# A change to a kernel

A Trainium2 kernel in raw Bass. Each change is traced through the code before it is run; then its result is given, and at the end why.

## The inputs

From the reference program:

~~~python
kernel_name = 'mk_recurrent_d1_jaxref_r8_89405d'
_drawn_inputs = setup_inputs
def setup_inputs(seed: int=0):
    np.random.seed(seed)
    _w = jnp.asarray
    def _L0_attn_setup():
        import jax, jax.numpy as jnp
        import numpy as np
        D = 128
        H = 16
        DH = D // H
        key = jax.random.key(seed)
        ks = jax.random.split(key, 7)
        s = 0.02
        return {'z': jax.random.normal(ks[0], (8, 128, D), dtype=jnp.float32), 'ln_w': jnp.ones((D,), dtype=jnp.float32), 'ln_b': jnp.zeros((D,), dtype=jnp.float32), 'W_qkv': jax.random.normal(ks[1], (D, 3 * D), dtype=jnp.float32) * s, 'b_qkv': jnp.zeros((3 * D,), dtype=jnp.float32), 'W_proj': jax.random.normal(ks[2], (D, D), dtype=jnp.float32) * s, 'b_proj': jnp.zeros((D,), dtype=jnp.float32)}
    _L0_attn_in = _L0_attn_setup()
    def _L0_ffn_setup():
        import jax, jax.numpy as jnp
        import numpy as np
        from jax import lax
        D = 128
        H = 512
        E = 8
        TOPK = 2
        key = jax.random.key(seed)
        ks = jax.random.split(key, 7)
        s = 0.02
        return {'x': jax.random.normal(ks[0], (2, 256, D), dtype=jnp.float32), 'W1': jax.random.normal(ks[1], (E, D, H), dtype=jnp.float32) * s, 'b1': jnp.zeros((E, H), dtype=jnp.float32), 'W2': jax.random.normal(ks[2], (E, H, D), dtype=jnp.float32) * s, 'b2': jnp.zeros((E, D), dtype=jnp.float32), 'Wr': jax.random.normal(ks[3], (D, E), dtype=jnp.float32) * s, 'br': jnp.zeros((E,), dtype=jnp.float32)}
    _L0_ffn_in = _L0_ffn_setup()
    _d = {'L0_attn_z': _L0_attn_in['z'], 'L0_attn_ln_w': _L0_attn_in['ln_w'], 'L0_attn_ln_b': _L0_attn_in['ln_b'], 'L0_attn_W_qkv': _L0_attn_in['W_qkv'], 'L0_attn_b_qkv': _L0_attn_in['b_qkv'], 'L0_attn_W_proj': _L0_attn_in['W_proj'], 'L0_attn_b_proj': _L0_attn_in['b_proj'], 'L0_ffn_W1': _L0_ffn_in['W1'], 'L0_ffn_b1': _L0_ffn_in['b1'], 'L0_ffn_W2': _L0_ffn_in['W2'], 'L0_ffn_b2': _L0_ffn_in['b2'], 'L0_ffn_Wr': _L0_ffn_in['Wr'], 'L0_ffn_br': _L0_ffn_in['br']}
    _x0 = _d['L0_attn_z']
    _d['L0_attn_z'] = jax.random.normal(jax.random.fold_in(jax.random.key(seed), 1), (4, 1024, 128), dtype=_x0.dtype)
    del _x0
    return _d
def setup_inputs(seed=0):
    import zlib
    import numpy as np
    out = dict(_drawn_inputs(seed))
    spreads = {'L0_attn_ln_w': (1.0, 0.6),
     'L0_attn_ln_b': (0.0, 0.8),
     'L0_attn_b_qkv': (0.0, 0.8),
     'L0_attn_b_proj': (0.0, 0.8),
     'L0_ffn_b1': (0.0, 0.8),
     'L0_ffn_b2': (0.0, 0.1),
     'L0_ffn_br': (0.0, 0.1)}
    factors = {'L0_attn_W_qkv': 8.0, 'L0_attn_W_proj': 8.0, 'L0_ffn_W1': 2.961, 'L0_ffn_W2': 2.671}
    for name, (base, spread) in spreads.items():
        noise = np.random.default_rng([zlib.crc32(name.encode()), seed]).standard_normal(out[name].shape)
        drawn = base * np.exp(spread * noise) if base else spread * noise
        out[name] = jnp.asarray(drawn.astype(out[name].dtype))
    for name, factor in factors.items():
        out[name] = (out[name] * factor).astype(out[name].dtype)
    return out
~~~

## The kernel

This version passes the check below. Parts that the changes do not touch are left out, as marked.

~~~python
from contextlib import ExitStack
import concourse.bass as bass
from concourse import mybir
ALU = mybir.AluOpType
ACT = mybir.ActivationFunctionType
AX = mybir.AxisListType
F32 = mybir.dt.float32
F32R = mybir.dt.float32r
BF16 = mybir.dt.bfloat16
I32 = mybir.dt.int32
P = 128
TG = 512
TT = TG // P
# ... lines 14 to 22 left out
class Chain:
    def __init__(self, eng, sem):
        self.eng, self.sem, self.n = eng, sem, 0
    def mark(self, ins):
        self.n += 1
        ins.then_inc(self.sem, 1)
# ... lines 29 to 39 left out
def attention_and_experts(nc, x, ln_w, ln_b, w_qkv, b_qkv, w_proj, b_proj, w1, b1, w2, b2, w_r, b_r, out):
    B, N, D = x.shape
    E, _, HID = w1.shape
    H = 16
    DH = D // H
    SCALE = float(DH) ** -0.5
    NG = B * N // TG
    HC = HID // P
    HT = E * HC
    KT = N // P
# ... lines 50 to 53 left out
    PAIRS = B * H // 2
    PB = H // 2
    QROWS = DH * SLOTS
    SROWS = QROWS + PARTS
    VR = DH + 1
# ... lines 59 to 66 left out
    assert D == P and N % TG == 0 and N // TG == 2 and HID % P == 0 and SROWS <= HALF
    x_g = x.rearrange("b (g t p) d -> (b g) p t d", p=P, t=TT)
    out_g = out.rearrange("b (g t p) d -> (b g) p t d", p=P, t=TT)
    q_dram = nc.dram_tensor("q_rows_dram", (B, D, SLOTS, N), BF16, kind="Internal").ap()
    k_dram = nc.dram_tensor("k_rows_dram", (B, D, SLOTS, N), BF16, kind="Internal").ap()
    w_dram = nc.dram_tensor("expert_w_dram", (NG, TT, E, P), F32, kind="Internal").ap()
    r_dram = nc.dram_tensor("rden_dram", (PAIRS, 2 * 2, TG), F32, kind="Internal").ap()
    m_dram = nc.dram_tensor("neg_max_dram", (PAIRS, NM, P), BF16, kind="Internal").ap()
    with ExitStack() as ctx:
# ... lines 76 to 79 left out
        xh = sb("xn_t_hi", [P, NG, TG], F32R)
        xl = sb("xn_t_lo", [P, NG, TG], F32R)
        ffn = sb("ffn_t", [P, NG, TG])
        v_sb = sb("v_sb", [P, B * KT, H, VR])
# ... lines 84 to 89 left out
        cols = sb("cols", [P, 64])
# ... lines 91 to 95 left out
        fs = lambda name, shape, dt=F32: sb(name, shape, dt, ffn_ctx)
        w1h = fs("w1_hi", [P, E, HID], F32R)
        w1l = fs("w1_lo", [P, E, HID], F32R)
        w2h = fs("w2_hi", [P, E, SC * D], F32R)
        w2l = fs("w2_lo", [P, E, SC * D], F32R)
        w2f = fs("w2_full", [P, E, D])
        wbc = fs("expert_w_bc", [P, WBR, TG])
        hh = fs("h_hi", [P, HR, TG], F32R)
        hl = fs("h_lo", [P, HR, TG], F32R)
        h32 = fs("h_split", [P, FR, TG])
        hf = fs("h_full", [P, 2, TG])
        prod = fs("prod", [P, 2, TG])
        acc = fs("acc", [P, TG])
        xz = fs("xz", [P, TT, D])
        xnT = fs("xn_t", [P, TG])
# ... lines 111 to 118 stand in the diff
        mv = fs("mean_var", [P, TT, 2])
        nwt = fs("newton", [P, 7, TT])
        guess = fs("guess", [P, TT], I32)
        lg = fs("logits", [P, TT, E])
        top = fs("top8", [P, TT, 8])
        rt = fs("router", [P, 6, TT, E])
        rs = fs("router_sum", [P, 2, TT])
        wT = xnT[0:TT * E, 0:P]
        gt = qkf[:, 0, :]
        rows = acc[0:48, 0:P]
        ffn_ctx.close()
        w_raw = ffn
        v_raw = v_sb[:, KT:, :, :].rearrange("p t h r -> p (t h r)")
        att_ctx = ExitStack()
        ats = lambda name, shape, dt=F32: sb(name, shape, dt, att_ctx)
        p_sb = ats("p_ring", [P, PR, 2, 2, TG])
        wp_sb = ats("wp_sb", [P, D])
        o_sb = ats("o_sb", [P, 2, TG])
        heads = ats("heads_t", [P, NG, TG])
        rden_t = ats("rden_t", [P, 2, 2, TG])
        den = ats("den", [P, 2, 2 * 2 * TG // P])
        rden = ats("rden", [P, 2, 2 * 2 * TG // P])
        wp_last = ats("wp_last", [2 * DH, D])
        rden_last = ats("rden_last", [P, 2, 2, TT])
        msa = ats("msa", [P, 2, TT, 2 * DH])
        msaT = ats("msa_t", [2 * DH, 2, TG])
        y = ats("y", [P, NG, TG])
        x_out = ats("x_out", [P, NG, TT, D])
        att_ctx.close()
# ... lines 148 to 153 stand in the diff
        early_bank = [bank[6], bank[7]]
        MAXES = [(p, t, c) for p in range(PAIRS) for t in range(NT) for c in range(2)]
        EARLY_PAIRS = 10
        EARLY = EARLY_PAIRS * 4 * NT
        BLOCKS = PAIRS * KT
        MAX_FROM = 2
        MAX_BLOCKS = BLOCKS - 2 * KT
        RING = []
        ring_at = {}
        ALL_SINGLES = [m + (hh,) for m in MAXES for hh in (1, 0)]
        SINGLES = ALL_SINGLES[EARLY:]
# ... lines 165 to 206 left out
        C_LNW, C_LNB, C_BQ, C_BK, C_BP = (HT + E + i for i in range(5))
        NROW = HT + E + 5
        BESIDE = NG - NG // B
        def col(i):
            return cols[:, i:i + 1]
        sems = {}
        def S(name):
            if name not in sems:
                sems[name] = sem("s_" + name)
            return sems[name]
        s_wbc = [sem(f"s_wbc{e}") for e in range(E)]
        def wait(eng, name, it, per, k):
            if isinstance(it, int):
                if it * per + k > 0:
                    eng.wait_ge(S(name), it * per + k)
            else:
                eng.wait_ge(S(name), it * per + k)
        def raw_slot(n):
            return n if n < RAW + RAW_V else n - RAW - RAW_V
        def raw(n):
            k = raw_slot(n)
            return w_raw[:, k, :] if k < RAW else v_raw[:, (k - RAW) * TG:(k - RAW + 1) * TG]
        def weights_lo(eng, n):
# ... lines 230 to 232 left out
            w = HID if n % 2 == 0 else SC * D
            eng.tensor_tensor(lo[:, e, :], raw(n)[:, 0:w], hi[:, e, :].bitcast(F32), ALU.subtract)\
                .then_inc(S("w_lo"), 1)
        def G(t, g):
            return t[:, g, :] if isinstance(g, int) else t[:, bass.ds(g, 1), :].rearrange("p a t -> p (a t)")
# ... lines 238 to 273 left out
        def expert_phase(experts, pre, first=None, extra=None):
            full = range(HT)
            extra = extra or {}
            for g in range(NG):
                now = {k: steps for k, steps in experts(g).items() if g or k not in AHEAD.values()}
# ... lines 279 to 286 left out
        def sp_weight(sp, n):
# ... lines 288 to 290 left out
            dst = raw(n)
            if n % 2 == 0:
                sp.dma_start(dst, w1[e, :, :]).then_inc(S(f"w_raw{slot}"), 16)
            else:
                sp.dma_start(dst[:, 0:SC * D].rearrange("p (c d) -> p c d", c=SC),
                             w2[e, 0:SC * P, :].rearrange("(c p) d -> p c d", p=P)).then_inc(S(f"w_raw{slot}"), 16)
        def sp_load_x(sp, g):
            wait(sp, "t2", g, 1, 0)
            src = x_g[g] if isinstance(g, int) else x_g[bass.ds(g, 1)].rearrange("a p t d -> (a p) t d")
            sp.dma_start(xz[:, :, :], src).then_inc(S("x"), 16)
        def sp_store_w(sp, g):
            wait(sp, "wT", g, 1, 1)
            dst = w_dram[g] if isinstance(g, int) else w_dram[bass.ds(g, 1)].rearrange("a t e p -> (a t) e p")
            sp.dma_start(dst.rearrange("t e p -> (t e) p"), wT).then_inc(S("w_st"), 16)
        def sp_store_qk(sp, g):
            b, half = g // 2, g % 2
            tokens = slice(half * TG, (half + 1) * TG) if isinstance(g, int) else bass.ds(half * TG, TG)
            def batch(t):
                return t[b] if isinstance(g, int) else t[bass.ds(b, 1)].rearrange("a r i t -> (a r) i t")
            wait(sp, "qp", g, 2, 1)
            dst = batch(q_dram)[:, :, tokens]
            sp.dma_start(dst[:, 0:3, :], qkp[:, 0, :, :]).then_inc(S("qp_st"), 16)
            sp.dma_start(dst[:, 3:5, :], qkp[:, 0, 0:2, :]).then_inc(S("qp_st"), 16)
            sp.dma_start(dst[:, 5:6, :], qkp[:, 0, 0:1, :]).then_inc(S("qp_st"), 16)
            wait(sp, "qp", g, 2, 2)
            dst = batch(k_dram)[:, :, tokens]
            sp.dma_start(dst[:, 0:2, :], qkp[:, 1, 0:2, :]).then_inc(S("qp_st"), 16)
            sp.dma_start(dst[:, 2:4, :], qkp[:, 1, 0:2, :]).then_inc(S("qp_st"), 16)
            sp.dma_start(dst[:, 4:6, :], qkp[:, 1, 0:3:2, :]).then_inc(S("qp_st"), 16)
        def sp_wbc(sp, g, e):
# ... lines 321 to 323 left out
            src = w_dram[g, :, e, :] if isinstance(g, int) else \
                w_dram[bass.ds(g, 1), :, e, :].rearrange("a t p -> (a t) p")
            sp.dma_start(wbc[:, e % WBR, :].rearrange("p (t c) -> p t c", t=TT), src.partition_broadcast(P))\
                .then_inc(s_wbc[e], 16)
        def sp_rows(sp, p, q_to, k_to, name):
            b, slot = p // PB, p % 2
            for hh in range(2):
                h = 2 * (p % PB) + hh
                rows = slice(HALF * hh, HALF * hh + QROWS)
                for t, to in ((q_dram, q_to[rows, slot, :]),
                              (k_dram, k_to[rows, slot, hh, :] if k_to is k_m else k_to[rows, slot, :])):
                    rows_of = t[b].rearrange("(h d) s t -> h (d s) t", d=DH)[h]
# ... lines 336 to 346 left out
        def sp_heads(sp, p):
            b, slot = p // PB, p % 2
            sp.wait_ge(S("oe"), p + 1)
            for hh in range(2):
                h = 2 * (p % PB) + hh
                for a in range(2):
                    at = VC * (2 * hh + a)
                    sp.dma_start(heads[DH * h:DH * (h + 1), 2 * b + a, :], o_sb[at:at + DH, slot, :])\
                        .then_inc(S(f"o_st{slot}"), 16)
            n = TG // den.shape[2]
            for t in range(4):
                sp.dma_start(den[t * n:(t + 1) * n, slot, :],
                             o_sb[VC * t + DH:VC * t + VR, slot, :].rearrange("a (n k) -> a n k", n=n))\
# ... lines 360 to 365 left out
        def sp_rden_in(sp, p):
# ... lines 367 to 370 left out
            for hh in range(2):
                h = 2 * (p % PB) + hh
                for a in range(2):
                    sp.dma_start(rden_t[DH * h:DH * (h + 1), b % 2, a, :],
                                 r_dram[p, 2 * hh + a, :].partition_broadcast(DH)).then_inc(S(f"r_ld{b}"), 16)
# ... lines 376 to 379 left out
        def sp_score_rows(sp, p):
            if p > 1:
                sp.wait_ge(S("S"), 2 * KT * (p - 1))
            sp_rows(sp, p, q_s, k_s, "st")
        @block.sync
        def _(sp):
            sp_load_x(sp, 0)
            for r0, r1, src in ((0, HT, b1.rearrange("e (c p) -> (e c) p", p=P)), (HT, HT + E, b2),
                                (C_LNW, C_LNW + 1, ln_w.rearrange("(a p) -> a p", a=1)),
                                (C_LNB, C_LNB + 1, ln_b.rearrange("(a p) -> a p", a=1)),
                                (C_BQ, C_BQ + 2, b_qkv[0:2 * D].rearrange("(a p) -> a p", p=P)),
# ... lines 391 to 403 stand in the diff
            sp_load_x(sp, 1)
            def spread_w(g, es=range(E)):
                for e in es:
                    sp_wbc(sp, g, e)
            for n in range(RAW + RAW_V, 2 * E):
                sp_weight(sp, n)
            sp_store_w(sp, 0)
            spread_w(0, range(WBR))
            sp_store_qk(sp, 0)
            spread_w(0, range(WBR, E))
            for g in range(1, NG):
# ... lines 415 to 441 left out
            sp.dma_start(wp_last[:, :], w_proj[D - 2 * DH:D, :]).then_inc(S("wp"), 16)
# ... lines 443 to 471 left out
        def _(pool):
# ... lines 473 to 478 left out
            def pre(g):
                def rest(w):
                    def step():
                        wait(pool, ("qf", "kf")[w], g, 1, 1)
                        pool.tensor_tensor(qkf[:, w, :], qkf[:, w, :], qkp[:, w, 0, :], ALU.subtract)\
                            .then_inc(S("r1"), 1)
                    return step
                def third(w):
                    def step():
                        wait(pool, "p1", g, 2, w + 1)
# ... lines 489 to 496 stand in the diff
                if p > 1:
                    pool.wait_ge(S("mT"), p - 1)
                r = nm[:, slot, :, :]
                part = [nmp[:, slot, :, i, :] for i in range(PARTS)]
                ch.mark(pool.tensor_copy(part[0], r))
                ch.sync()
                ch.mark(pool.tensor_tensor(r, r, part[0], ALU.subtract))
                ch.sync()
                ch.mark(pool.tensor_copy(part[1], r))
                ch.end()
                pool.tensor_tensor(part[2], r, part[1], ALU.subtract).then_inc(S("nmp"), 1)
            def newton(g, k):
                def step():
                    if g == 0 and k == 1:
                        return
                    y, hv, a = (nwt[:, i, :] for i in (1 if k == 1 else 4, 2, 3))
                    wait(pool, "guess", g, 2, k)
                    for n in range(NEWTON):
                        ch.mark(pool.tensor_tensor(a, y, y, ALU.mult))
                        ch.sync()
                        ch.mark(pool.tensor_tensor(a, a, hv, ALU.mult))
                        ch.sync()
                        ch.mark(pool.tensor_scalar(a, a, 1.5, None, ALU.add))
                        if n < NEWTON - 1:
                            ch.sync()
                            ch.mark(pool.tensor_tensor(y, y, a, ALU.mult))
                            ch.sync()
                    if k == 1:
                        ch.sync()
                        ch.mark(pool.tensor_tensor(y, y, a, ALU.mult))
                        ch.end()
                        pool.tensor_tensor(nwt[:, 5, :], nwt[:, 6, :], y, ALU.mult).then_inc(S("nwt"), 1)
                    else:
                        ch.end()
                        pool.tensor_tensor(y, y, a, ALU.mult).then_inc(S("nwt"), 1)
                return step
            def experts(g):
                def add(e):
                    def step():
# ... lines 536 to 538 left out
                        pool.tensor_tensor(acc[:, :], acc[:, :], prod[:, e % 2, :], ALU.add).then_inc(S("acc"), 1)
# ... lines 540 to 550 left out
                plan = {4 * e + 8: [add(e)] for e in range(1, E - 1)}
# ... lines 552 to 560 left out
            def value_ones():
                pool.wait_ge(S("w_lo"), 2 * E)
                pool.memset(v_sb[:, :, :, DH:VR], 1.0).then_inc(S("v_ones"), 1)
            def normalise_heads(b):
                last = b == B - 1
                rows = slice(0, D - 2 * DH) if last else slice(0, D)
# ... lines 567 to 569 left out
                for a in range(2):
                    g = 2 * b + a
                    pool.tensor_tensor(heads[rows, g, :], heads[rows, g, :], rden_t[rows, b % 2, a, :], ALU.mult)\
# ... lines 573 to 582 left out
            for p in range(EARLY_PAIRS, PAIRS):
                g = p - EARLY_PAIRS
                if g < NG:
                    pool.tensor_tensor(y[:, g, :], xh[:, g, :].bitcast(F32), xl[:, g, :].bitcast(F32),
                                       ALU.add).then_inc(S("xf"), 1)
# ... lines 588 to 592 left out
        def _(act):
            act.wait_ge(S("cols_t"), 1)
            act.activation(cols[:, 0:NROW], b7[:, 0:NROW], ACT.Copy).then_inc(S("cols"), 1)
            def weights_hi(n):
                e, slot = n // 2, raw_slot(n)
                hi = (w1h, w2h)[n % 2]
                act.wait_ge(S(f"w_raw{slot}"), 16 if slot == n else 32)
                w = HID if n % 2 == 0 else SC * D
                act.activation(hi[:, e, :], raw(n)[:, 0:w], ACT.Copy).then_inc(S("w_hi"), 1)
            def pre(g):
                def normalise():
                    wait(act, "nwt", g, 2, 1)
                    for t in range(TT):
                        i = act.activation(xz[:, t, :], xz[:, t, :], ACT.Identity, scale=nwt[:, 1, t:t + 1],
                                           bias=nwt[:, 5, t:t + 1])
                    i.then_inc(S("xn"), 1)
# ... lines 609 to 615 stand in the diff
                def z_t():
# ... lines 617 to 623 stand in the diff
                    wait(act, "nwt", g, 2, 2)
                    wait(act, "t1", g, 1, 1)
                    for t in range(TT):
                        i = act.activation(xz[:, t, :], xz[:, t, :], ACT.Copy, scale=nwt[:, 4, t:t + 1])
                    i.then_inc(S("zn"), 1)
                def qk(w):
                    def step():
                        wait(act, ("q", "k")[w], g, 1, 1)
                        wait(act, "qp", g, 2, w - 1)
                        if w == 0 and g > 1:
                            act.wait_ge(S("gated"), g - 1)
                        bk, bias = ((b5, C_BQ), (b6, C_BK))[w]
                        act.activation(qkf[:, w, :], bk[:, :], ACT.Identity, bias=col(bias))
                        wait(act, "qp_st", g, QP_ST, 0)
                        act.activation(qkp[:, w, 0, :], bk[:, :], ACT.Identity, bias=col(bias))\
                            .then_inc(S(("qf", "kf")[w]), 1)
                    return step
                def tanh():
                    wait(act, "dlt", g, 1, 1)
                    act.activation(rt[:, 1, :, :], rt[:, 0, :, :], ACT.Tanh, scale=0.5).then_inc(S("th"), 1)
                def w_t():
# ... lines 645 to 651 stand in the diff
                        wait(act, "h", g, HT, i + 1)
                        up = bank[i % 2][:, :]
                        if not split(i):
                            wait(act, "m2", g, HT, i + 1 - 2 * HC)
                            act.activation(hf[:, (i // HC) % 2, :], up, ACT.Gelu, bias=col(C_B1 + i))\
                                .then_inc(S("hf"), 1)
                            return
                        j = nth(i)
                        before = chunk(j - HR) if j >= HR else chunk(j - HR + HS) - HT
                        wait(act, "m2", g, HT, before + 1)
                        act.activation(hh[:, (g * HS + j) % HR, :], up, ACT.Gelu, bias=col(C_B1 + i))\
                            .then_inc(S("hh"), 1)
                        hl_done(act, g, chunk(j - FR) if j >= FR else chunk(j - FR + HS) - HT)
                        act.activation(h32[:, (g * HS + j) % FR, :], up, ACT.Gelu, bias=col(C_B1 + i))\
                            .then_inc(S("h32"), 1)
                    return step
                def gate():
                    wait(act, "acc", g, E - 1, E - 1)
                    act.wait_ge(S("qp"), 2 * (g + 2))
                    act.activation(gt, ffn[:, g, :], ACT.Tanh, scale=0.5).then_inc(S("gate"), 1)
# ... lines 672 to 675 left out
            def neg_max_t(p, early=False):
                m_tr = (b5 if early else ring_bank(("mT", p)))[0:NM, 0:P // 2].bitcast(BF16)
# ... lines 678 to 680 left out
                act.activation(nmT[:, p % 2, :], m_tr, ACT.Copy).then_inc(S("mTc"), 1)
# ... lines 682 to 686 left out
            def o_copy(p):
# ... lines 688 to 691 left out
                act.activation(o_sb[:, p % 2, :], o_bank[:, :], ACT.Copy).then_inc(S("oe"), 1)
            for n in range(BLOCKS):
                p, kt = divmod(n, KT)
                for a in range(2):
# ... lines 696 to 699 left out
                    act.activation(p_sb[:, n % PR, a, :, :].rearrange("p h t -> p (h t)"), scores_bank[s % 2],
                                   ACT.Exp, scale=SCALE).then_inc(S("P"), 1)
# ... lines 702 to 708 left out
            act.activation(msaT[:, 0, :], bank[0][0:2 * DH, :], ACT.Copy).then_inc(S("tmc_a"), 1)
        @block.tensor
        def _(pe):
            pe.wait_ge(S("ident"), 2)
            pe.wait_ge(S("rows"), 6 * 16)
            pe.transpose(b7[:, 0:NROW], rows[0:NROW, :], ident[0:NROW, 0:NROW]).then_inc(S("cols_t"), 1)
            def pre(g):
                def t1():
                    wait(pe, "xn", g, 1, 1)
                    wait(pe, "wT", g, 1, 0)
                    turned = sum(t < (g - 1) * HT + 9 for t in EARLY_TURN)
                    if turned:
                        pe.wait_ge(S("mTc"), turned)
                    for t in range(TT):
                        m = pe.transpose(b5[:, t * P:(t + 1) * P], xz[:, t, :], ident[:, :])
# ... lines 724 to 741 stand in the diff
                    pe.matmul(b5[:, :], wqkv_sb[:, 0:D], znT[:, :], start=True, stop=True).then_inc(S("q"), 1)
                    pe.matmul(b6[:, :], wqkv_sb[:, D:2 * D], znT[:, :], start=True, stop=True).then_inc(S("k"), 1)
                def w_t():
                    wait(pe, "w", g, 1, 1)
# ... lines 746 to 758 stand in the diff
                        if i == 0:
                            wait(pe, "xl", g, 1, 1)
                        if isinstance(g, int) and g == 0 and i % HC == 0:
                            n = 2 * (i // HC) + 2
                            pe.wait_ge(S("w_lo"), n)
                        gelu_done(pe, g, i - 2)
                        e, c = i // HC, i % HC
                        o = bank[i % 2][:, :]
                        ws = slice(c * P, (c + 1) * P)
                        pe.matmul(o, w1h[:, e, ws], G(xh, g), start=True, stop=False)
# ... lines 769 to 771 left out
                def down(i):
                    def step():
# ... lines 774 to 777 left out
                        ws = slice(c * D, (c + 1) * D)
                        if not split(i):
                            wait(pe, "hf", g, E, e + 1)
                            if isinstance(g, int) and g == 0 and e == 0:
# ... lines 782 to 796 left out
            def early_scores(m):
# ... lines 798 to 802 left out
                pe.matmul(early_bank[m % 2][:, :], q_m[:, p % 2, t * P:(t + 1) * P],
                          k_m[:, p % 2, hh, c * TG:(c + 1) * TG], start=True, stop=True).then_inc(S("M"), 1)
            def max_scores(u):
# ... lines 806 to 808 left out
                if u == 0:
                    pe.wait_ge(S("R"), EARLY)
                    pe.wait_ge(S("mTc"), EARLY_PAIRS)
                    pe.wait_ge(S("vd"), NG)
                ring_free(pe, ("max", u))
                rows = slice(HALF * hh, HALF * hh + QROWS)
                pe.matmul(ring_bank(("max", u))[:, :], q_m[rows, p % 2, t * P:(t + 1) * P],
                          k_m[rows, p % 2, hh, c * TG:(c + 1) * TG], start=True, stop=True).then_inc(S("M"), 1)
            def m_t(p, early=False):
# ... lines 818 to 822 left out
                m_tr = (b5 if early else ring_bank(("mT", p)))[0:NM, 0:P // 2].bitcast(BF16)
# ... lines 824 to 832 left out
            def scores(s, singles):
# ... lines 834 to 841 left out
                for hh in range(2):
                    rows = slice(HALF * hh, HALF * hh + SROWS)
                    i = pe.matmul(scores_bank[s % 2][:, hh * TG:(hh + 1) * TG], k_s[rows, slot, kt * P:(kt + 1) * P],
                                  q_s[rows, slot, a * TG:(a + 1) * TG], start=True, stop=True)
# ... lines 846 to 848 left out
            def pv(n):
# ... lines 850 to 859 left out
                for hh in range(2):
                    for a in range(2):
                        at = VC * (2 * hh + a)
                        i = pe.matmul(o_bank[at:at + VR, :], v_sb[:, b * KT + kt, 2 * (p % PB) + hh, :],
# ... lines 864 to 866 left out
            def last_out():
                pe.wait_ge(S("oe"), PAIRS)
                for j in range(TT):
# ... lines 870 to 872 left out
            def last_turn(a):
                pe.wait_ge(S("od"), 1)
                pe.wait_ge(S("P"), 2 * BLOCKS)
                for j in range(TT):
                    m = pe.transpose(bank[a][0:2 * DH, j * P:(j + 1) * P], msa[:, a, j, :], ident[:, :])
                m.then_inc(S("tm"), 1)
            def project(g):
# ... lines 880 to 885 left out
                rows = slice(0, D) if g < BESIDE else slice(0, D - 2 * DH)
# ... lines 887 to 893 left out
            def y_turn(g):
# ... lines 895 to 897 left out
                for t in range(TT):
# ... lines 899 to 936 left out
        def _(dve):
            ch = Chain(dve, S("dve_own"))
            def guess_rsqrt(g, k):
                def step():
                    v, y, hv = (nwt[:, i, :] for i in (0, 1 if k == 1 else 4, 2))
                    if k == 1:
                        ch.mark(dve.tensor_scalar(v, mv[:, :, 1], EPS, None, ALU.add))
                        ch.mark(dve.tensor_scalar(nwt[:, 6, :], mv[:, :, 0], -1.0, None, ALU.mult))
                    else:
                        wait(dve, "nwt", g, 2, 1)
                        r = nwt[:, 1, :]
                        ch.mark(dve.tensor_tensor(v, mv[:, :, 1], r, ALU.mult))
                        ch.sync()
                        ch.mark(dve.tensor_tensor(v, v, r, ALU.mult))
                        ch.sync()
                        ch.mark(dve.tensor_scalar(v, v, EPS, None, ALU.add))
                    ch.sync()
                    ch.mark(dve.tensor_scalar(guess[:, :], v.bitcast(I32), 1, None, ALU.logical_shift_right))
                    ch.mark(dve.tensor_scalar(hv, v, -0.5, None, ALU.mult))
                    ch.sync()
                    dve.tensor_scalar(y.bitcast(I32), guess[:, :], -1.0, float(RSQRT_GUESS), ALU.mult, ALU.add)\
                        .then_inc(S("guess"), 1)
                    if g == 0 and k == 1:
                        newton()
                return step
            def newton():
                y, hv, a = (nwt[:, i, :] for i in (1, 2, 3))
                dve.wait_ge(S("guess"), 1)
                for n in range(NEWTON):
                    ch.mark(dve.tensor_tensor(a, y, y, ALU.mult))
                    ch.sync()
                    ch.mark(dve.tensor_tensor(a, a, hv, ALU.mult))
                    ch.sync()
                    ch.mark(dve.scalar_tensor_tensor(y, a, 1.5, y, ALU.add, ALU.mult))
                    ch.sync()
                dve.tensor_tensor(nwt[:, 5, :], nwt[:, 6, :], y, ALU.mult).then_inc(S("nwt"), 1)
            def spread(t0, t1):
                def step():
                    for t in range(t0, t1):
                        i = dve.bn_stats(st1[:, t, :], xz[:, t, :])
                    ch.mark(i)
                return step
            def moments():
                ch.sync()
                for t in range(TT):
                    i = dve.bn_aggr(mv[:, t, :], st1[:, t, :])
                ch.mark(i)
                ch.sync()
            def pre(g):
                def x_here():
                    wait(dve, "x", g, 16, 16)
                def low_x():
                    wait(dve, "xh", g, 1, 1)
# ... lines 990 to 997 stand in the diff
                        i = dve.max(top[:, t, :], lg[:, t, :])
                    ch.mark(i)
                    ch.sync()
                    dve.tensor_tensor(rt[:, 0, :, :], lg[:, :, :], top[:, :, 0:1].broadcast_to([P, TT, E]),
                                      ALU.subtract).then_inc(S("dlt"), 1)
                    ch.mark(dve.tensor_tensor(rt[:, 2, :, :], lg[:, :, :], top[:, :, 1:2].broadcast_to([P, TT, E]),
                                              ALU.is_ge))
                def router_weights():
                    wait(dve, "th", g, 1, 1)
                    ch.mark(dve.tensor_scalar(rt[:, 3, :, :], rt[:, 1, :, :], 1.0, None, ALU.add))
                    ch.mark(dve.tensor_scalar(rt[:, 4, :, :], rt[:, 1, :, :], -1.0, 1.0, ALU.mult, ALU.add))
                    ch.sync()
                    ch.mark(dve.reciprocal(rt[:, 4, :, :], rt[:, 4, :, :]))
                    ch.sync()
                    ch.mark(dve.tensor_tensor(rt[:, 3, :, :], rt[:, 3, :, :], rt[:, 4, :, :], ALU.mult))
                def router_sum():
                    ch.sync()
                    ch.mark(dve.tensor_tensor(rt[:, 3, :, :], rt[:, 3, :, :], rt[:, 2, :, :], ALU.mult))
                    ch.sync()
                    ch.mark(dve.tensor_reduce(rs[:, 0, :], rt[:, 3, :, :], AX.X, ALU.add))
                    ch.sync()
                    ch.mark(dve.reciprocal(rs[:, 1, :], rs[:, 0, :]))
                def router_done():
                    ch.end()
                    wait(dve, "wt", g, 1, 0)
                    dve.tensor_tensor(rt[:, 5, :, :], rt[:, 3, :, :],
                                      rs[:, 1, :].unsqueeze(2).broadcast_to([P, TT, E]), ALU.mult)\
                        .then_inc(S("w"), 1)
                def second(w):
                    def step():
# ... lines 1028 to 1046 stand in the diff
                        j = nth(i)
                        wait(dve, "h32", g, HS, j + 1)
                        before = chunk(j - HR) if j >= HR else chunk(j - HR + HS) - HT
                        wait(dve, "m2", g, HT, before + 1)
                        dve.tensor_tensor(hl[:, (g * HS + j) % HR, :], h32[:, (g * HS + j) % FR, :],
                                          hh[:, (g * HS + j) % HR, :].bitcast(F32), ALU.subtract)\
                            .then_inc(S("hl_v"), 1)
                    return step
                def combine(e):
                    def step():
                        wait(dve, "m2", g, HT, (e + 1) * HC)
                        if isinstance(g, int):
# ... lines 1059 to 1065 left out
                        dst = prod[:, e % 2, :] if e else acc[:, :]
                        dve.scalar_tensor_tensor(dst, bank[2 + e % 2][:, :], col(C_B2 + e), wbc[:, e % WBR, :],
                                                 ALU.add, ALU.mult).then_inc(S("stt"), 1)
                    return step
                def total():
                    wait(dve, "stt", g, E, E)
                    wait(dve, "acc", g, E - 1, E - 2)
                    dve.tensor_tensor(G(ffn, g), acc[:, :], prod[:, (E - 1) % 2, :], ALU.add).then_inc(S("acc"), 1)
                def gated():
                    wait(dve, "gate", g, 1, 1)
                    dve.scalar_tensor_tensor(ffn[:, g, :], gt, 1.0, ffn[:, g, :], ALU.add, ALU.mult)\
# ... lines 1077 to 1096 left out
                halves = [mx[:, p % MXR, c, :].rearrange("p (h t) -> p h t", h=2) for c in range(2)]
                dve.tensor_tensor(nm[:, p % 2, :, :], halves[0], halves[1], ALU.min).then_inc(S("mn"), 1)
            def early_max(m):
                def step():
                    p, t, c, hh = ALL_SINGLES[m]
                    if p >= MXR and (t, c, hh) == (0, 0, 1):
                        dve.wait_ge(S("mn"), p - MXR + 1)
                    dve.wait_ge(S("M"), m + 1)
                    dve.tensor_reduce(mx[:, p % MXR, c, hh * NT + t:hh * NT + t + 1], early_bank[m % 2], AX.X, ALU.max,
                                      negate=True).then_inc(S("R"), 1)
                return step
# ... lines 1108 to 1114 stand in the diff
                beside.setdefault(EARLY_AT[m], []).append(early_max(m))
            for p in range(EARLY_PAIRS):
                beside.setdefault(EARLY_MIN[p], []).append(lambda p=p: half_min(p))
            prepare_first(pre, experts, {12: lo(range(2)), 14: lo([2]), 17: lo([3]), 21: lo(range(4, RAW))}, AHEAD_V)
            expert_phase(experts, pre, first={2 * (n - RAW) + 6: lo([n]) for n in range(RAW, 2 * E)}, extra=beside)
            def head_rden(p):
                slot = p % 2
                dve.wait_ge(S(f"den{slot}"), 64 * (p // 2 + 1))
                if p > 1:
                    dve.wait_ge(S(f"r_st{slot}"), 16 * (p // 2))
                dve.reciprocal(rden[:, slot, :], den[:, slot, :]).then_inc(S("rd"), 1)
            def last_head_out():
                dve.wait_ge(S("ot"), 1)
                turned = o_bank[:, :].rearrange("p (j h a r) -> p h a j r", h=2, a=2, r=VC)
                dve.reciprocal(rden_last[:, :, :, :], turned[:, :, :, :, DH]).then_inc(S("rd"), 1)
                dve.wait_ge(S("rd"), PAIRS)
                for hh in range(2):
                    i = dve.tensor_tensor(msa[:, :, :, DH * hh:DH * (hh + 1)], turned[:, hh, :, :, 0:DH],
                                          rden_last[:, hh, :, :].unsqueeze(3).broadcast_to([P, 2, TT, DH]), ALU.mult)
                i.then_inc(S("od"), 1)
            def last_copy():
                dve.wait_ge(S("tm"), 2)
                dve.tensor_copy(msaT[:, 1, :], bank[1][0:2 * DH, :]).then_inc(S("tmc"), 1)
            def sum_y(g):
                wait(dve, "tp", 0, 0, g + 1)
                wait(dve, "xf", 0, 0, g + 1)
                dve.scalar_tensor_tensor(y[:, g, :], project_bank(g)[:, :], col(C_BP), y[:, g, :],
                                         ALU.add, ALU.add).then_inc(S("y"), 1)
            def gate_y(g):
# ... lines 1144 to 1148 left out
                dve.tensor_tensor(y[:, g, :], y[:, g, :], ffn[:, g, :], ALU.mult).then_inc(S("yg"), 1)
            def finish(g):
# ... lines 1151 to 1153 left out
                dst = x_out[:, g, :, :]
                dve.scalar_tensor_tensor(dst, y_bank(g)[:, :].rearrange("p (t d) -> p t d", d=D),
                                         0.5 if g < NG - 1 else 1.0, dst,
                                         ALU.mult, ALU.add).then_inc(S("ty"), 1)
# ... lines 1158 to 1161 left out
            dve.wait_ge(S("vd"), NG)
# ... lines 1163 to 1206 left out
~~~

## The check

Each version is built for the chip and then run in the instruction-level simulator with its race detector on. The run must end, and the outputs must be finite and agree with the reference within bounds. A version can fail by a data race, a semaphore race, a deadlock, NaN or inf, wrong values, a read of memory that it has not written, or a refusal by the build. The simulator fills memory that was never written with NaN and refuses most reads of bytes that still belong to an earlier tile.

## Change 1, to the kernel above

~~~diff
--- before.py
+++ after.py
@@ -111,8 +111,8 @@
         znT = fs("zn_t", [P, TG])
         qkf = fs("qk_full", [P, 2, TG])
         qkp = fs("qk_parts", [P, 2, PARTS, TG], BF16)
-        wqkv_sb = fs("wqkv_sb", [P, 3 * D])
-        wr_sb = fs("wr_sb", [P, E])
+        wqkv_sb = fs("wqkv_sb", [P, 3 * D + E])
+        wvr_sb = wqkv_sb[:, 2 * D:3 * D + E]
         bv_bc = fs("bv_bc", [P, D])
         br_bc = fs("br_bc", [P, E])
         st1 = fs("bn_parts", [P, TT, 6])
@@ -148,6 +148,8 @@
         psum = ctx.enter_context(nc.psum_tensor("psum", [P, 8 * TG], F32))
         bank = [psum[:, i * TG:(i + 1) * TG] for i in range(8)]
         b5, b6, b7 = bank[5], bank[4], bank[7]
+        lv_at = 5 * TG - (D + E)
+        lv = psum[:, lv_at:lv_at + TT * (D + E)].rearrange("p (t c) -> p t c", c=D + E)
         scores_bank = [psum[:, 2 * i * TG:(2 * i + 2) * TG] for i in range(2)]
         o_bank = bank[4]
         ring = [bank[5], bank[6], bank[7]]
@@ -391,13 +393,13 @@
                                 (C_BP, C_BP + 1, b_proj.rearrange("(a p) -> a p", a=1))):
                 sp.dma_start(rows[r0:r1, :], src).then_inc(S("rows"), 16)
             sp_weight(sp, 0)
-            sp.dma_start(wr_sb[:, :], w_r).then_inc(S("const"), 16)
+            sp.dma_start(wqkv_sb[:, 3 * D:3 * D + E], w_r).then_inc(S("wr"), 16)
             sp_weight(sp, 1)
-            sp.dma_start(wqkv_sb[:, :], w_qkv).then_inc(S("const"), 16)
-            sp.dma_start(br_bc[:, :], b_r.partition_broadcast(P)).then_inc(S("const"), 16)
+            sp.dma_start(wqkv_sb[:, 0:3 * D], w_qkv).then_inc(S("wqkv"), 16)
+            sp.dma_start(br_bc[:, :], b_r.partition_broadcast(P)).then_inc(S("br"), 16)
+            sp.dma_start(bv_bc[:, :], b_qkv[2 * D:3 * D].partition_broadcast(P)).then_inc(S("bv"), 16)
             for n in (2, 3):
                 sp_weight(sp, n)
-            sp.dma_start(bv_bc[:, :], b_qkv[2 * D:3 * D].partition_broadcast(P)).then_inc(S("const"), 16)
             sp.dma_start(w2f[:, :, :], w2.rearrange("e (c p) d -> p e c d", p=P)[:, :, SC, :]).then_inc(S("w2f"), 16)
             for n in range(4, RAW + RAW_V):
                 sp_weight(sp, n)
@@ -489,8 +491,8 @@
                         pool.tensor_tensor(qkp[:, w, 2, :], qkf[:, w, :], qkp[:, w, 1, :], ALU.subtract)\
                             .then_inc(S("qp"), 1)
                     return step
-                return {4: [newton(g, 1)], 10: [newton(g, 2)], 21: [rest(0)], 22: [rest(1)],
-                        25: [third(0)], 26: [third(1)]}
+                return {4: [newton(g, 1)], 10: [newton(g, 2)], 22: [rest(0)], 23: [rest(1)],
+                        26: [third(0)], 27: [third(1)]}
             def neg_parts(p):
                 slot = p % 2
                 pool.wait_ge(S("mn"), p + 1)
@@ -609,7 +611,7 @@
                 def x_t():
                     wait(act, "t1", g, 1, 1)
                     wait(act, "xl", g, 1, 0)
-                    wait(act, "lg", g, 1, 0)
+                    wait(act, "lv", g, 1, 0)
                     wait(act, "w_st", g, 16, 0)
                     act.activation(xnT[:, :], b5[:, :], ACT.Copy).then_inc(S("xnT"), 1)
                     act.activation(xh[:, g, :], b5[:, :], ACT.Copy).then_inc(S("xh"), 1)
@@ -617,7 +619,7 @@
                     if isinstance(g, int) and g == 0:
                         act.wait_ge(S("cols"), 1)
                     wait(act, "t2", g, 1, 1)
-                    wait(act, "v", g, 1, 0)
+                    wait(act, "k", g, 1, 0)
                     act.activation(znT[:, :], b6[:, :], ACT.Identity, scale=col(C_LNW), bias=col(C_LNB))\
                         .then_inc(S("znT"), 1)
                 def z_scale():
@@ -645,7 +647,12 @@
                     wait(act, "wt", g, 1, 1)
                     wait(act, "w_st", g, 16, 0)
                     act.activation(wT, b5[0:TT * E, 0:P], ACT.Copy).then_inc(S("wT"), 1)
-                return {7: [normalise], 10: [x_t], 13: [z_scale], 15: [z_t], 17: [tanh], 19: [qk(0)], 21: [qk(1)], 23: [w_t]}
+                def value_weights():
+                    act.wait_ge(S("lnb_v"), 1)
+                    act.activation(wvr_sb[:, 0:D], wvr_sb[:, 0:D], ACT.Copy, scale=col(C_LNW))\
+                        .then_inc(S("wv"), 1)
+                return {7: [normalise], 9: [value_weights] if g == 0 else [], 10: [x_t], 13: [z_scale], 17: [z_t, tanh],
+                        20: [qk(0)], 22: [qk(1)], 24: [w_t]}
             def experts(g):
                 def gelu(i):
                     def step():
@@ -724,18 +731,24 @@
                     m.then_inc(S("t1"), 1)
                 def t2():
                     wait(pe, "zn", g, 1, 1)
-                    wait(pe, "vd", g, 1, 0)
+                    wait(pe, "vd", g, 1, 1)
                     for t in range(TT):
                         m = pe.transpose(b6[:, t * P:(t + 1) * P], xz[:, t, :], ident[:, :])
                     m.then_inc(S("t2"), 1)
-                def logits():
+                def value_bias():
+                    pe.wait_ge(S("cols"), 1)
+                    pe.wait_ge(S("wqkv"), 16)
+                    pe.matmul(b7[:, 0:D], col(C_LNB).broadcast_to([P, P]), wqkv_sb[:, 2 * D:3 * D],
+                              start=True, stop=True).then_inc(S("lnb_v"), 1)
+                def logits_and_values():
                     wait(pe, "xh", g, 1, 1)
+                    wait(pe, "kf", g, 1, 0)
                     if g == 0:
-                        pe.wait_ge(S("const"), 4 * 16)
+                        pe.wait_ge(S("wr"), 16)
+                        pe.wait_ge(S("wv"), 1)
                     for t in range(TT):
-                        m = pe.matmul(b5[:, t * E:(t + 1) * E], xnT[:, t * P:(t + 1) * P], wr_sb[:, :],
-                                      start=True, stop=True)
-                    m.then_inc(S("lg"), 1)
+                        m = pe.matmul(lv[:, t, :], xnT[:, t * P:(t + 1) * P], wvr_sb, start=True, stop=True)
+                    m.then_inc(S("lv"), 1)
                 def qk():
                     wait(pe, "znT", g, 1, 1)
                     wait(pe, "dlt", g, 1, 1)
@@ -746,13 +759,7 @@
                     wait(pe, "qf", g, 1, 1)
                     pe.transpose(b5[0:TT * E, 0:P], rt[:, 5, :, :].rearrange("p t e -> p (t e)"), ident[:, :])\
                         .then_inc(S("wt"), 1)
-                def v():
-                    wait(pe, "kf", g, 1, 1)
-                    for t in range(TT):
-                        m = pe.matmul(b6[:, t * P:(t + 1) * P], znT[:, t * P:(t + 1) * P], wqkv_sb[:, 2 * D:3 * D],
-                                      start=True, stop=True)
-                    m.then_inc(S("v"), 1)
-                return {9: [t1], 12: [logits], 15: [t2], 18: [qk], 21: [w_t], 25: [v]}
+                return {8: [value_bias] if g == 0 else [], 9: [t1], 12: [logits_and_values], 16: [t2], 19: [qk], 22: [w_t]}
             def experts(g):
                 def up(i):
                     def step():
@@ -990,8 +997,10 @@
                     dve.tensor_tensor(G(xl, g), xnT[:, :], G(xh, g).bitcast(F32), ALU.subtract)\
                         .then_inc(S("xl"), 1)
                 def router_top():
-                    wait(dve, "lg", g, 1, 1)
-                    ch.mark(dve.tensor_tensor(lg[:, :, :], b5[:, 0:TT * E].rearrange("p (t e) -> p t e", e=E),
+                    wait(dve, "lv", g, 1, 1)
+                    if g == 0:
+                        dve.wait_ge(S("br"), 16)
+                    ch.mark(dve.tensor_tensor(lg[:, :, :], lv[:, :, D:D + E],
                                               br_bc[:, :].unsqueeze(1).broadcast_to([P, TT, E]), ALU.add))
                     ch.sync()
                     for t in range(TT):
@@ -1028,19 +1037,26 @@
                         wait(dve, "r1", g, 2, w + 1)
                         dve.tensor_copy(qkp[:, w, 1, :], qkf[:, w, :]).then_inc(S("p1"), 1)
                     return step
+                def value_bias():
+                    dve.wait_ge(S("lnb_v"), 1)
+                    dve.wait_ge(S("bv"), 16)
+                    dve.tensor_tensor(bv_bc[:, :], b7[:, 0:D], bv_bc[:, :], ALU.add).then_inc(S("bv_done"), 1)
                 def values():
-                    wait(dve, "v", g, 1, 1)
+                    wait(dve, "lv", g, 1, 1)
+                    if g == 0:
+                        dve.wait_ge(S("bv_done"), 1)
+                    wait(dve, "nwt", g, 2, 2)
                     if g == 2:
                         dve.wait_ge(S("w_lo"), 2 * E)
-                    dst = v_sb[:, g * TT:(g + 1) * TT, :, 0:DH] if isinstance(g, int) else \
-                        v_sb[:, bass.ds(g * TT, TT), :, 0:DH]
-                    dve.tensor_tensor(dst, b6[:, :].rearrange("p (t h d) -> p t h d", h=H, d=DH),
-                                      bv_bc[:, :].rearrange("p (h d) -> p h d", h=H).unsqueeze(1)
-                                      .broadcast_to([P, TT, H, DH]), ALU.add).then_inc(S("vd"), 1)
+                    for t in range(TT):
+                        i = dve.scalar_tensor_tensor(
+                            v_sb[:, g * TT + t, :, 0:DH], lv[:, t, 0:D].rearrange("p (h d) -> p h d", h=H),
+                            nwt[:, 4, t:t + 1], bv_bc[:, :].rearrange("p (h d) -> p h d", h=H), ALU.mult, ALU.add)
+                    i.then_inc(S("vd"), 1)
                 return {0: [x_here, spread(0, 1)], 1: [spread(1, 4)], 3: [moments, guess_rsqrt(g, 1)],
-                        7: [guess_rsqrt(g, 2)], 12: [low_x], 15: [router_top],
+                        7: [guess_rsqrt(g, 2)], 11: [value_bias] if g == 0 else [], 12: [low_x], 14: [router_top, values],
                         17: [router_weights], 18: [router_sum], 19: [router_done],
-                        24: [second(0)], 25: [second(1)], 28: [values]}
+                        25: [second(0)], 26: [second(1)]}
             def experts(g):
                 def low_h(i):
                     def step():
@@ -1108,7 +1124,7 @@
             def lo(ns):
                 return [lambda n=n: weights_lo(dve, n) for n in ns]
             def o_zero():
-                dve.wait_ge(S("vd"), NG)
+                dve.wait_ge(S("kf"), NG)
                 dve.memset(o_bank[:, :], 0.0).then_inc(S("o_zero"), 1)
             beside = {(NG - 1) * HT + 2: [o_zero]}
             for m in range(EARLY):
~~~

### Trace

1. The hunks, in order.
- SBUF: `wqkv_sb` becomes [P, 3D+E] = 392 columns and absorbs `wr_sb`. `wvr_sb` views columns 256..391.
- PSUM: `lv` starts at column 2424 with four blocks of 136.
- SP: `const` splits into `wr`, `wqkv`, `br`, `bv`, and the bv load moves earlier.
- Pool: rest/third move to steps 22, 23, 26, 27.
- ACT: `x_t` waits `lv`; `z_t` waits `k`; `value_weights` is new; steps shift.
- PE: `t2` waits `vd` g+1; `value_bias` is new on b7; logits and values merge; `v` is removed.
- DVE: router reads `lv`; `value_bias` is new; `values` becomes four scalar_tensor_tensor at step 14; `o_zero` waits `kf`.

2. Space and bank geometry. 384+8 columns become 392, so growth is nil. `lv_at` = 2560-136 = 2424. Block 0 is 2424..2559, the tail of bank 4. Blocks 1, 2, 3 are 2560..2695, 2696..2831, 2832..2967, all in bank 5 (ends 3071). No matmul output crosses a bank. `b6` is bank 4 and `b5` is bank 5. Router_top reads both banks in one instruction; the Trainium skill's advanced details state that trn2 allows one instruction to read several PSUM banks.

3. Does the merged matmul overwrite live PSUM? In b5 the last content is t1's transposes, read by two ACT copies. PE does `wait(pe, "xh", g, 1, 1)`, on the second copy, and ACT is strict FIFO. In b6 the last content is k of group g-1, read twice in `qk(1)`; `kf` increments on the second read and PE does `wait(pe, "kf", g, 1, 0)`. At g=0 nothing precedes; at g=3 it needs kf>=3. Both banks are free.

4. Who reads `lv` before it is overwritten? Router_top, then four values instructions on DVE, the last carrying `vd`. `t2` writes b6 after `wait(pe, "vd", g, 1, 1)`: vd>=1 at g=0, >=8 at g=7. The router read completes before a `ch.sync()`, hence before vd. `qk` writes b5 later on PE and also waits znT, behind which ACT's b6 read has ended. Next group's t1 and lv follow on the same queue. Closed.

5. Removed waits. `v` guarded znT; the remaining readers are the q and k matmuls, k last, and `wait(act, "k", g, 1, 0)` covers them since matmuls complete in order. `lg` guarded xnT; all xnT matmuls now end in `lv`. wT aliases xnT[0:32, 0:128]: its write waits `wt`, which follows `w` from DVE, after low_x and after lv. The old vd>=g wait of t2 is subsumed. The old `const` wait of 64 covered four loads: wr is waited by PE, wqkv by PE in value_bias ahead of qk, br and bv by DVE. Each has its own semaphore and waits for the full 16.

6. value_bias on PE: `pe.wait_ge(S("cols"), 1)` covers both ACT's read of b7 and the write of cols. The stationary operand is [P,128] with step 0 and the moving one is Wv, both fp32. The result is sum_k lnb[k]·Wv[k,n] on all 128 output partitions. The Trainium skill states no rule against a zero-step stationary operand. DVE adds b7 (PSUM) and bv_bc (SBUF) in place after lnb_v and bv. Later bank 7 users on PE come after vd>=1, which DVE issues after that read.

7. value_weights on ACT scales Wv in place. Could PE still be reading the raw Wv? `act.wait_ge(S("lnb_v"), 1)` closes that, and makes wqkv and cols visible too, because PE waited on both. ACT's same-engine read of cols is thus ordered through PE. PE waits `wv` and `wr` before first use. Columns 256..383 are scaled once, and qk reads only 0..255. The wr columns 384..391 stay untouched.

8. Algebra. z = lnw·(xn·r2)+lnb, with r2 = nwt[:,4]. So v = r2·(xn@(lnw·Wv)) + (lnb@Wv + bv). xnT holds unscaled xn, r2 is per token on partition p and tile t, and the new instruction computes `lv * nwt[:,4,t] + bv_bc`. It matches. Logits keep xn@w_r + b_r.

9. Does values see a finished nwt row 4? `wait(dve, "nwt", g, 2, 2)` needs 2 at g=0 and 16 at g=7. DVE gives the first increment at g=0 and Pool the rest, two per group. Rewriting begins in DVE's next guess, behind values. Operands: one PSUM input, one SBUF input, a [P,1] fp32 scalar, output [P,16,8] in SBUF; legal.

10. v_sb rows 8 and up hold raw weights. Values for g=2 retains `dve.wait_ge(S("w_lo"), 2 * E)`. Moving from step 28 to 14 matters only if those subtractions are behind it on DVE; they lie in `first` at 2*(n-RAW)+6, n up to 15. `lo(range(4, RAW))` does work only when RAW>4, giving at most step 26 of the first expert pass. Group 2 is prepared after that.

11. Deadlock trace per group: ACT7 xn, PE9 t1, ACT10 xh, PE12 lv, DVE14 dlt and vd (also Pool10 nwt, from DVE7), ACT13 zn, PE16 t2, ACT17 znT then th, DVE17 th, PE19 q/k, ACT20 qf, PE22 needs DVE19 and ACT20, ACT24 wT. Pool22 needs qf and Pool23 needs kf from ACT22; DVE25/26 follow; Pool26/27 follow them. Every wait points to an equal or earlier step. At g=0: PE8, then ACT9 and DVE11, with no return edge. SP issues every needed load before `sp_load_x(sp, 1)`, which waits t2>=1.

12. `o_zero` writes bank 4 after kf>=8, the last ACT read of b6; lv's reads precede that through vd, t2 and k. The later `max_scores` still waits vd.

13. Unseen: EARLY_TURN placement and m_t's guard on b5, and prepare_first with its AHEAD keys. t1's printed mTc count is unchanged. PE's w_t moves only from 21 to 22; nothing printed shows a collision.

14. Weighing. No fault follows from the printed lines. The riskiest new access is `lv` straddling banks 4 and 5 while t2 rewrites bank 4; `wait(pe, "vd", g, 1, 1)` closes it. Residual doubt lies in the unseen early turns and the zero-step weights operand. The forecast is a pass.

Verdict before the run: it passes the check (chance of passing: 83 in 100).

### Result

The version passed the check. It also gave the right result on a Trainium2 chip.

## Why change 1 passed

A near version failed with a data race:

~~~text
PsumBankConflict: PSUM bank conflict (core 0): PE WRITE(psum) and the earlier DVE READ(psum) both use PSUM bank 4, partitions 0-31, and nothing orders them: the earlier instruction is DVE instruction #38 and engine PE is only synchronized with DVE instructions through #37.
Prior Instruction I-13302 : DVE TensorTensor wait:S[s_br]>=16 out=[dt.float32@logits_set:[[32, 128], [1, 32]]] in=[dt.float32@psum_set+2552:[[4096, 128], [136, 4], [1, 8]], dt.float32@br_bc_set:[[8, 128], [0, 4], [1, 8]]] op=AluOpType.add  update:S[s_dve_own]++1
[cut]
~~~

From that version to this one:

~~~diff
--- before.py
+++ after.py
@@ -1055,5 +1055,5 @@
                     i.then_inc(S("vd"), 1)
                 return {0: [x_here, spread(0, 1)], 1: [spread(1, 4)], 3: [moments, guess_rsqrt(g, 1)],
-                        7: [guess_rsqrt(g, 2)], 11: [value_bias] if g == 0 else [], 12: [low_x], 14: [values, router_top],
+                        7: [guess_rsqrt(g, 2)], 11: [value_bias] if g == 0 else [], 12: [low_x], 14: [router_top, values],
                         17: [router_weights], 18: [router_sum], 19: [router_done],
                         25: [second(0)], 26: [second(1)]}
~~~

The place most easily broken is bank 4, which `lv` now shares with `t2`. `lv_at` is 2424, so block 0's logits lie in columns 2552 to 2559, the end of bank 4 (2048 to 2559). `router_top` therefore reads the bank that `t2` overwrites through `b6`.

`t2` does not wait for `dlt`. Its only wait tied to this group's `lv` readers is `wait(pe, "vd", g, 1, 1)`. `14: [router_top, values]` makes that enough: the router's add is marked and passed by `ch.sync()` before `values` raises `vd`.

The near version had `[values, router_top]`. Its message names the add reading `psum_set+2552`, DVE #38, with PE synchronized only through #37, likely the last `values` instruction. So `vd` came before the router's read, and nothing ordered that read against a PE write to bank 4, likely `t2`'s transposes.

The rule that the message applies is the Trainium skill's in "PSUM — Partial Sum Buffer": two engines must be kept apart per bank and quadrant, not per address. Here the addresses overlap as well, because the last of `t2`'s four transposes writes columns 2432 to 2559.

Before the change the logits came from `b5` and `t2` wrote `b6`, different banks. The next PE write to `b5`, in `qk`, waited for `dlt`. The near version on a chip: not run.

The trace in hindsight. The forecast was right. Step 4 decided it: it put `router_top` before the four `values` instructions and tied the router's read to `vd` through `ch.sync()`, exactly the order that the near version reverses. Step 14 names the same access and wait, though not the list order on which the wait depends. The chip result settles step 14's doubt about the zero-step stationary operand of step 6 in this use, and the right values bear out step 8's algebra. Steps 10, 11 and 13 rested partly on left-out lines: the value of `RAW`, the waits inside `sp_weight`, and the early turns with `prepare_first`. The pass shows no fault there.

To carry over. When a PSUM result is widened across a bank boundary, list every reader of each bank by engine, and check that the semaphore guarding the bank's next write is raised after the last of them, including readers placed later in the same step list.
